# A change to a kernel

A Trainium2 kernel in raw Bass. Each change is traced through the code before it is run; then its result is given, and at the end why.

## The kernel

This version passes the check below. Parts that the changes do not touch are left out, as marked.

~~~python
import math
from contextlib import ExitStack
import concourse.bass as bass
from concourse import mybir
def vit_tower(nc, x, ln1_g, ln1_b, w_proj, b_proj, ln2_g, ln2_b, theta, w_comb, router,
              w_exp, out, slot_x):
    f32 = mybir.dt.float32
    f16 = mybir.dt.float16
    bf16 = mybir.dt.bfloat16
    i32 = mybir.dt.int32
    u32 = mybir.dt.uint32
    ALU = mybir.AluOpType
    ACT = mybir.ActivationFunctionType
    AX = mybir.AxisListType.X
    TILES, P, KT, TOKX = x.shape
    TOK = TOKX - 1
    ONE_Q = TOK // 32 * 32
    D = w_proj.shape[1]
    D2 = D - P
    KD = KT * P
    SEQ = 9
    IMGS = TOK // SEQ
    SPARE = 128
    NTOK = out.shape[0] - SPARE
    LAST = NTOK - (TILES - 1) * TOK
    Q = theta.shape[0]
    HEADS = 12
    DK = Q // HEADS
    HB = 4
    HA = HEADS // HB
    DX = DK + 1
    E, _, EW = w_exp.shape
    HID = 768
    W2 = 2 * HID
    BLK = 256
    STEPS = HID // BLK
    HT = BLK // P
    CHUNK = P
    MORE = (2 * NTOK - 1) // CHUNK
    CHUNKS = E + MORE
    ROW = D + (P - D2) + 2
    NP = 8
    PW = EW // NP
    STAGES = 7
    GROUPS = [(0, 3), (3, 5)]
    GN = 3
    POOL_FIRST = 50
    VEC_TILES = (1, 2, 4)
    EPS = 1e-5
    BIG = 512.0
    MAGIC = 1.5 * 2.0 ** 23
    TURN = 2 * math.pi
    ROOT_SEED = float(0x5F1FFFF9)
    ROOT = ((0.703952253, 0.703952253 * 2.38924456), (0.50000016, 1.50000048))
    EARLY = 4
    YB = 4
    PB = 4
    VEC_PIECES = tuple(range(52, 64))
    VEC_STEPS = (3, 5, 6, 8, 9, 11, 12, 14, 15, 16, 17, 18)
    def on_pool(n):
        return n not in VEC_PIECES
    def splits_of(n, pool):
        return sum(on_pool(i) == pool for i in range(n + 1))
    def splits(n):
        return splits_of(n, on_pool(n))
    def spread(ap, dim, n):
        shape = list(ap.shape)
        shape[dim] = n
        return ap.broadcast_to(shape)
    ctx = ExitStack()
    with ctx:
        def sb(name, shape, dt=f32):
            return ctx.enter_context(nc.sbuf_tensor(name, shape, dt))
        def sem(name):
            return ctx.enter_context(nc.semaphore(name))
        experts = sb("experts", [P, E * EW])
# ... lines 77 to 84 left out
        GS = 4
        NG = KT // GS
# ... lines 87 to 90 left out
        def carve(size, dt=f32):
            nonlocal at
            at += size
            assert at <= E * EW
            return flat[:, at - size:at].bitcast(dt)
# ... lines 96 to 113 left out
        before = sb("before", [P, P], bf16)
# ... lines 115 to 144 left out
        QP = TILES * HEADS * 32
        QT = GN * HA * TOK
        XN = 2 * GN * TOK
        LATER = 4 * ROW + 3 * CHUNK + 6 * BLK + YB * D
        SHARED = max(QP + QT + XN, LATER)
        shared = sb("shared", [P, SHARED])
        qp = shared[:, 0:QP].rearrange("p (t h d) -> p t h d", t=TILES, h=HEADS)
        qT = shared[:, QP:QP + QT].rearrange("p (i a t) -> p i a t", i=GN, a=HA)
        xnT = shared[:, QP + QT:QP + QT + XN].rearrange("p (k t n) -> p k t n", k=2, t=GN)
        PRB = HB * HA * TOK
        probs = flat[:, (E - 1) * EW:(E - 1) * EW + 2 * PRB].rearrange("p (i b a t) -> p i b a t", i=2, b=HB, a=HA)
        blanks = flat[:, EARLY * EW - MORE * ROW:EARLY * EW].rearrange("p (k w) -> p k w", k=MORE)
        csum = h1[:, 0, :]
        c1_row = h1[ONE_Q:TOKX, 1, :]
        pick_one = yy[ONE_Q:TOKX, 0, 0, 0:TOK]
        pvT = sb("pvT", [P, 2, HA, TOK])
        rden = sb("rden", [P, HEADS])
        o = sb("o", [P, GN, Q])
        oT = sb("oT", [Q, GN, TOK])
        xs = sb("xs", [P, TILES, 2, ROW])
        top = sb("top", [P, TILES, 8])
        logit = sb("logit", [P, TILES, E])
        topi = sb("topi", [P, TILES, 8], u32)
        gap = sb("gap", [P, TILES])
        gexp = sb("gexp", [P, TILES])
        wsel = sb("wsel", [P, 3, TILES])
        hot = sb("hot", [P, 2, TILES, E])
        either = sb("either", [P, TILES + 1, E], bf16)
        place = sb("place", [P, TILES + 1, E])
        val = sb("val", [P, TILES, E])
        slot_val = sb("slot_val", [P, TILES, E])
        full = sb("full", [P, E])
        HALF = E // 2
        cum = sb("cum", [P, 2, HALF + E])
        base = sb("base", [P, E])
        posm = sb("posm", [P, 2, TILES, E])
        posf = sb("posf", [P, 2, TILES])
        posi = sb("posi", [P, 2, TILES], u32)
        cmp = sb("cmp", [P, MORE, E])
        cexp = sb("cexp", [P, MORE])
        word = sb("word", [P, 1])
# ... lines 186 to 191 left out
        def reuse_shared(words, dt=f32):
            nonlocal at2
            at2 += words
            assert at2 <= SHARED
            return shared[:, at2 - words:at2].bitcast(dt)
# ... lines 197 to 209 left out
        PARTS = 2 * D
# ... lines 211 to 214 left out
        def picks(c):
            return picks3[:, c % PB] if c % PB < 3 else picks1
        BANK = 512
        ps = ctx.enter_context(nc.psum_tensor("ps", [P, 8 * BANK], f32))
        def pcol(b, off, n, rows=P):
            return ps[0:rows, b * BANK + off:b * BANK + off + n]
        Y_BANKS = (3, 6)
        GROUP_AT = (0, 2 * BANK)
        SPARE_AT = (BANK + 256, 2 * BANK + 456)
        XN_AT = ((3 * BANK, 4 * BANK), (5 * BANK, 5 * BANK + 2 * TOK))
        TURN_BANK = (7, 0, 1, 3, 2)
        HOME = (0, 1, 7, 2, 7)
        def group_of(t):
            return 0 if t < GROUPS[0][1] else 1
        def logit_at(t):
            return (3 if t < GROUPS[0][1] else 5) * BANK + BANK - TILES * E + t * E
        def emb_at(t):
            g = group_of(t)
            return GROUP_AT[g] + (t - GROUPS[g][0]) * 256
        def ssq_at(t):
            return (7 if t < GROUPS[0][1] else 2) * BANK + 500 + t
        def in_group(g, off, n, rows):
            return ps[0:rows, GROUP_AT[g] + off:GROUP_AT[g] + off + n]
        def in_bank(g, off, width, n):
            return ps[0:TOK, GROUP_AT[g]:GROUP_AT[g] + n * 256].rearrange("p (t c) -> p t c", c=256)[:, :, off:off + width]
        def scratch(g, n, off=0):
            return ps[0:TOK, SPARE_AT[g] + off:SPARE_AT[g] + off + n]
# ... lines 242 to 275 left out
        probs_ready = sem("probs_ready")
        pv_done = sem("pv_done")
        pvT_ready = sem("pvT_ready")
        back_done = sem("back_done")
        o_ready = sem("o_ready")
        oT_done = sem("oT_done")
        oT_ready = sem("oT_ready")
        proj_done = sem("proj_done")
        h1_kept = sem("h1_kept")
        xn_ready = sem("xn_ready")
        xs_ready = sem("xs_ready")
        parts_high = sem("parts_high")
        parts_ready = sem("parts_ready")
        picks_ready = sem("picks_ready")
        xnT_done = sem("xnT_done")
        xnT_ready = sem("xnT_ready")
        logits_done = sem("logits_done")
        gap_ready = sem("gap_ready")
        gexp_ready = sem("gexp_ready")
        hot_ready = sem("hot_ready")
        share_ready = sem("share_ready")
        either_ready = sem("either_ready")
        ranks_done = sem("ranks_done")
        place_ready = sem("place_ready")
        meta_ready = sem("meta_ready")
        meta_read = sem("meta_read")
        word_ready = sem("word_ready")
        scattered = sem("scattered")
        xc_in = [sem(f"xc_in{j}") for j in range(4)]
        xcT_done = sem("xcT_done")
        xh_ready = sem("xh_ready")
        xcT_ready = sem("xcT_ready")
        gu_done = sem("gu_done")
        act_ready = sem("act_ready")
        hid_ready = sem("hid_ready")
# ... lines 311 to 319 left out
        N_CONSTS = 7 * 16
        KC = KT // 4
        NSTEP = CHUNKS * STEPS
        def vec_ssq(t):
            return t in VEC_TILES
        def tiles_before(t):
            return sum(vec_ssq(i) == vec_ssq(t) for i in range(t))
        def wait_added(eng, t, j):
            if t < 0 or j < 1:
                return
            eng.wait_ge(sq_used_vec if vec_ssq(t) else sq_used_pool, (NG - 1) * tiles_before(t) + j)
        def wait_x(eng, t, j):
            if t == 0:
                eng.wait_ge(x0_in[j], 16)
            else:
                eng.wait_ge(x_in[t % 2], 16 * ((t + 1) // 2))
        def wait_split(eng, n):
            for pool in (True, False):
                if count := splits_of(n, pool):
                    eng.wait_ge(split_pool if pool else split_vec, count)
        def wait_rows(eng, c):
            d = c - E
            eng.wait_ge(xc_in[d % 4], 16 * (d // 4 + 1))
        def take_rest(eng, ops, n):
            e, j = divmod(n, NP)
            to = 2 * e * EW + j * PW
            eng.wait_ge(hi_done, n + 1)
            ops.tensor_tensor(lo_w[:, to + EW:to + EW + PW], stage[:, n % STAGES, :], hi_w[:, to:to + PW],
                              ALU.subtract).then_inc(split_pool if on_pool(n) else split_vec, 1)
        block = ctx.enter_context(nc.Block())
        @block.sync
        def _(sp):
            def load_pieces(n0, n1):
                for n in range(n0, n1):
                    e, j = divmod(n, NP)
                    k = n % STAGES
                    if n >= STAGES:
                        sp.wait_ge(split_pool if on_pool(n - STAGES) else split_vec, splits(n - STAGES))
                    sp.dma_start(stage[:, k, :], w_exp[e, :, j * PW:(j + 1) * PW]).then_inc(stage_in[k], 16)
            sp.dma_start(gcol[:, :], ln1_g).then_inc(gain_in, 16)
            wsrc = w_proj.rearrange("(p k) d -> p k d", p=P)
            for j in range(4):
                ks = slice(j * KC, (j + 1) * KC)
                sp.dma_start(wraw[:, ks, :], wsrc[:, ks, :]).then_inc(w_in[j], 16)
                sp.dma_start(xbuf[:, 0, ks, :], x[0, :, ks, :]).then_inc(x0_in[j], 16)
            sp.dma_start(bcol[:, :], ln1_b).then_inc(bias_in, 16)
            sp.dma_start(xbuf[:, 1], x[1]).then_inc(x_in[1], 16)
            for dst, src in ((theta_b, theta), (ln2g_b, ln2_g), (ln2b_b, ln2_b), (bproj_b, b_proj)):
                sp.dma_start(dst[:, :], spread(src.rearrange("(o n) -> o n", o=1), 0, P)).then_inc(consts_in, 16)
            sp.dma_start(wcomb[:, :], w_comb).then_inc(consts_in, 16)
            sp.dma_start(rt1[:, :], router[0:P, :]).then_inc(consts_in, 16)
            sp.dma_start(rt2[:, :], router[P:D, :]).then_inc(consts_in, 16)
            load_pieces(0, 2 * STAGES + 2)
            sp.wait_ge(blank_ready, 1)
            sp.dma_start(slot_x[E * CHUNK:CHUNKS * CHUNK, :].rearrange("(p k) w -> p k w", k=MORE), blanks).then_inc(blank_out, 16)
            sp.dma_start(out[NTOK:NTOK + SPARE, :], blanks[0:SPARE, 0, 0:D]).then_inc(blank_out, 16)
            load_pieces(2 * STAGES + 2, 50)
            sp.wait_ge(h1_kept, len(GROUPS))
            for a, n, rows in ((0, TILES - 1, TOK), (TILES - 1, 1, LAST)):
                sp.dma_start(out[a * TOK:a * TOK + n * rows, :].rearrange("(t p) d -> p t d", p=rows),
                             h1[0:rows, a:a + n, :]).then_inc(out_base, 16)
            load_pieces(50, NP * E)
            sp.wait_ge(scattered, 16 * 2 * TILES)
            for c in range(E, CHUNKS):
                d = c - E
                if d >= 4:
                    sp.wait_ge(y_out[(c - 4) % YB], 16 * ((c - 4) // YB + 1))
                sp.dma_start(xc[:, d % 4, :], slot_x[c * CHUNK:(c + 1) * CHUNK, :]).then_inc(xc_in[d % 4], 16)
            for j in range(YB):
                sp.wait_ge(y_out[j], 16 * (CHUNKS // YB))
        @block.gpsimd
        def _(pool):
            steps = [0]
            def link(ins):
                steps[0] += 1
                ins.then_inc(pchain, 1)
                pool.wait_ge(pchain, steps[0])
# ... lines 397 to 420 left out
            def square_adds(t):
# ... lines 422 to 426 left out
                g.tensor_tensor(acc[:, 0:2], acc[:, 0:2], acc[:, 2:4], ALU.add).then_inc(ssq_ready_pool, 1)
            def rests(n0, n1):
                for n in range(n0, n1):
                    if on_pool(n):
                        take_rest(pool, g, n)
            def low_parts(gr):
                t0, t1 = GROUPS[gr]
                pool.wait_ge(parts_high, gr + 1)
                g.tensor_tensor(parts[0:TOK, t0:t1, D:P + P], xs[0:TOK, t0:t1, 0, P:D], parts[0:TOK, t0:t1, P:D], ALU.subtract)
                g.tensor_tensor(parts[0:TOK, t0:t1, P + P:], xs[0:TOK, t0:t1, 0, 0:P], parts[0:TOK, t0:t1, 0:P],
                                ALU.subtract).then_inc(parts_ready, 1)
            square_adds(0)
            g.memset(blanks[:, :, :], 0.0)
            pool.wait_ge(pool_iota, 1)
            link(g.tensor_scalar(eighth[:, :], validi[:, 0:1], MORE / CHUNK, 0.5 * MORE / CHUNK - 0.5, ALU.mult, ALU.add))
            link(g.tensor_scalar(eighth[:, :], eighth[:, :], MAGIC, None, ALU.add))
            link(g.tensor_scalar(eighth[:, :], eighth[:, :], MAGIC, -float(CHUNK), ALU.subtract, ALU.mult))
            g.tensor_scalar(blanks[:, :, ROW - 2].bitcast(i32), spare_no[:, :], eighth[:, 0:1], None, ALU.add).then_inc(blank_ready, 1)
            rests(0, 9)
            square_adds(3)
            for t in range(TILES):
                for k in range(2):
                    g.iota(xs[:, t, k, ROW - 2:ROW - 1].bitcast(i32), pattern=[[0, 1]], base=t * TOK, channel_multiplier=1)
            rests(9, 43)
            low_parts(0)
            rests(43, 45)
            low_parts(1)
            rests(45, POOL_FIRST)
            pool.wait_ge(place_ready, 1)
            g.tensor_tensor(meta[0:TOK, :, :, 0], spread(row_no[0:TOK, :].rearrange("p (t o) -> p t o", o=1), 2, E),
                            place[0:TOK, 0:TILES, :], ALU.subtract)
            pool.wait_ge(share_ready, 1)
            link(g.tensor_tensor(wsel[0:TOK, 1, :], wsel[0:TOK, 0, :], gexp[0:TOK, :], ALU.mult))
            for k in range(2):
                last = g.tensor_tensor(wboth[0:TOK, k], hot[0:TOK, k], spread(wsel[0:TOK, k, :].rearrange("p (t o) -> p t o", o=1), 2, E), ALU.mult)
            link(last)
            link(g.tensor_tensor(wboth[0:TOK, 2], wboth[0:TOK, 0], wboth[0:TOK, 1], ALU.add))
            link(g.tensor_copy(meta[0:TOK, :, :, 1], wboth[0:TOK, 2]))
            link(g.tensor_tensor(wboth[0:TOK, 0], wboth[0:TOK, 2], meta[0:TOK, :, :, 1], ALU.subtract))
            g.tensor_scalar(meta[0:TOK, :, :, 2], wboth[0:TOK, 0], 4096.0, None, ALU.mult).then_inc(meta_ready, 1)
            def over(w):
                return spread(w.rearrange("p (o e) -> p o e", o=1), 1, TILES)
            link(g.tensor_scalar(full[:, :], place[:, TILES, :], 1.0 / CHUNK, -1.0 / CHUNK - 0.5 + 0.5 / CHUNK, ALU.mult, ALU.add))
            link(g.tensor_scalar(full[:, :], full[:, :], MAGIC, None, ALU.add))
            more, ends = cum[:, 0, HALF:], cum[:, 1, HALF:]
            link(g.tensor_scalar(base[:, :], full[:, :], MAGIC, 0.0, ALU.subtract, ALU.max))
            link(g.tensor_copy(more, base[:, :]))
            link(g.tensor_tensor(ends, more, cum[:, 0, HALF - 1:HALF - 1 + E], ALU.add))
            link(g.tensor_tensor(more, ends, cum[:, 1, HALF - 2:HALF - 2 + E], ALU.add))
            link(g.tensor_tensor(ends, more, cum[:, 0, HALF - 4:HALF - 4 + E], ALU.add))
            g.tensor_tensor(cmp[:, :, :], c_iota[:, :, :], spread(cum[:, 1:2, HALF:], 1, MORE), ALU.subtract)
            link(g.tensor_tensor(base[:, :], ends, base[:, :], ALU.subtract))
            g.tensor_scalar(cmp[:, :, :], cmp[:, :, :], 0.0, None, ALU.is_ge)
            link(g.tensor_scalar(base[:, :], base[:, :], float(CHUNK), None, ALU.mult))
            g.tensor_tensor(cmp[:, :, 0:4], cmp[:, :, 0:4], cmp[:, :, 4:8], ALU.add)
            link(g.tensor_tensor(base[:, :], base[:, :], away[:, :], ALU.add))
            g.tensor_tensor(cmp[:, :, 0:2], cmp[:, :, 0:2], cmp[:, :, 2:4], ALU.add)
            link(g.tensor_scalar(posm[0:TOK, 0], place[0:TOK, 0:TILES, :], float(CHUNK), None, ALU.is_ge))
# ... lines 485 to 503 left out
            link(last)
            def scatter_rows(n0, n1):
                for n in range(n0, n1):
                    t, k = divmod(n, 2)
                    rows = TOK if t < TILES - 1 else LAST
                    pool.indirect_dma_start(
                        out=slot_x, out_offset=bass.IndirectOffsetOnAxis(ap=posi[0:rows, k, t:t + 1], axis=0),
                        in_=xs[0:rows, t, k, :], in_offset=None).then_inc(scattered, 16)
            def add_out(c):
                pool.wait_ge(y_ready, c + 1)
                if c < E:
                    rows = slot_row[:, c:c + 1]
                else:
                    wait_rows(pool, c)
                    rows = xc[:, (c - E) % 4, ROW - 2:ROW - 1].bitcast(u32)
                if c:
                    pool.wait_ge(y_out[(c - 1) % YB], 16 * ((c - 1) // YB + 1))
                pool.indirect_dma_start(
                    out=out, out_offset=bass.IndirectOffsetOnAxis(ap=rows, axis=0),
                    in_=yc[:, c % YB, :], in_offset=None, compute_op=ALU.add).then_inc(y_out[c % YB], 16)
            pool.wait_ge(blank_out, 32)
            pool.wait_ge(xs_ready, len(GROUPS))
            pool.wait_ge(out_base, 32)
            rests(POOL_FIRST, 52)
            scatter_rows(0, 5)
            add_out(0)
            scatter_rows(5, 10)
            for c in range(1, CHUNKS):
                add_out(c)
        @block.scalar
        def _(sc):
            a = nc.scalar
            def squares(t, j0, j1):
                for j in range(j0, j1):
                    wait_x(sc, t, j * GS // KC)
                    if j == 0 and t >= 2:
                        sc.wait_ge(ssq_done, t - 1)
                    if j > 2:
                        wait_added(sc, t, j - 2)
                    elif j > 0:
                        wait_added(sc, t - 1, j + NG - 3)
                    dst = ssq[:, t % 2] if j == 0 else sq[:, ((NG - 1) * t + j) % 2]
                    a.activation(dst, xbuf[:, t % 2, j * GS:(j + 1) * GS, 0:TOK], ACT.Square).then_inc(sq_ready, 1)
            def high_parts(n0, n1):
                for n in range(n0, n1):
                    e, j = divmod(n, NP)
                    to = 2 * e * EW + j * PW
                    if n == NP * 2:
                        sc.wait_ge(csum_ready, 1)
                    if n == NP * (EARLY - 1):
                        sc.wait_ge(blank_out, 32)
                    if n == NP * EARLY:
                        sc.wait_ge(tok_done, TILES)
                        sc.wait_ge(ssq_done, TILES)
                        sc.wait_ge(vec_consts, 1)
                    sc.wait_ge(stage_in[n % STAGES], 16 * (n // STAGES + 1))
                    a.copy(hi_w[:, to:to + PW], stage[:, n % STAGES, :]).then_inc(hi_done, 1)
            def load_x(t):
                sc.wait_ge(tok_done, t - 1)
                sc.wait_ge(sq_ready, NG * (t - 1))
                sc.dma_start(xbuf[:, t % 2], x[t]).then_inc(x_in[t % 2], 16)
            def cosine(n, dst, left, turned):
                sc.wait_ge(left_ready, n + 1)
                a.activation(turned, left, ACT.Abs).then_inc(abs_ready, 1)
                sc.wait_ge(abs_ready, n + 1)
                a.activation(dst, turned, ACT.Sin, bias=halfpi[0:TOK, 0:1], scale=-TURN).then_inc(cos_ready, 1)
            def cosine_of(gr):
                t0, t1 = GROUPS[gr]
                near = in_bank(gr, 0, Q, t1 - t0)
                cosine(gr + 1, near, in_bank(gr, Q, Q, t1 - t0), near)
            def turned(t):
                sc.wait_ge(qT_done, t + 1)
                if t >= GN:
                    sc.wait_ge(scores_done, t - GN + 1)
                a.copy(qT[:, t % GN], pcol(TURN_BANK[t], 0, HA * TOK).rearrange("p (a t) -> p a t", a=HA)).then_inc(qT_ready, 1)
            def load_table(kind):
                a.activation(preload[:, :], halfpi[:, :], kind)
            def attend(t):
# ... lines 582 to 584 left out
                a.activation(probs[0:TOK, t % 2].rearrange("p b a t -> p b (a t)"),
                             ps[0:TOK, 3 * BANK:7 * BANK].rearrange("p (b n) -> p b n", b=HB)[:, :, 0:HA * TOK],
                             ACT.Exp, scale=DK ** -0.5).then_inc(probs_ready, 1)
            def weighed_out(t):
                sc.wait_ge(pv_done, t + 1)
                if t >= 2:
                    sc.wait_ge(back_done, t - 1)
                a.copy(pvT[:, t % 2], pcol(HOME[t], 0, HA * TOK).rearrange("p (a t) -> p a t", a=HA)).then_inc(pvT_ready, 1)
            def outputs(t):
                sc.wait_ge(oT_done, t + 1)
                if t >= GN:
                    sc.wait_ge(proj_done, 1)
                a.copy(oT[:, t % GN, :], pcol(HOME[t], 0, TOK, Q)).then_inc(oT_ready, 1)
            def keep_h1(g):
                t0, t1 = GROUPS[g]
                sc.wait_ge(xn_ready, g + 1)
                a.copy(h1[0:TOK, t0:t1, :], in_bank(g, 0, D, t1 - t0)).then_inc(h1_kept, 1)
            def rows(g):
                t0, t1 = GROUPS[g]
                n = t1 - t0
                sc.wait_ge(xn_ready, g + 1)
                sc.wait_ge(xnT_done, g + 1)
                if g:
                    sc.wait_ge(logits_done, g)
                for k, (at, rows_k) in enumerate(zip(XN_AT[g], (P, D2))):
                    last = a.copy(xnT[0:rows_k, k, 0:n, :], ps[0:rows_k, at:at + n * TOK].rearrange("p (t c) -> p t c", t=n))
                last.then_inc(xnT_ready, 1)
                a.copy(parts[0:TOK, t0:t1, 0:D], xs[0:TOK, t0:t1, 0, 0:D]).then_inc(parts_high, 1)
            def choice_copy(i):
                g, part_n = divmod(i, 3)
                t0, t1 = GROUPS[g]
                if part_n == 0:
                    a.copy(xs[0:TOK, t0:t1, 1, 0:D], xs[0:TOK, t0:t1, 0, 0:D])
                else:
                    ins = a.copy(xs[0:TOK, t0:t1, 2 - part_n, D:ROW - 2], xs[0:TOK, t0:t1, 0, P:D])
                    if part_n == 2:
                        ins.then_inc(xs_ready, 1)
# ... lines 622 to 624 left out
            for j in range(NG):
                squares(1, j, j + 1)
                if 3 <= j <= 5:
                    high_parts(j - 3, j - 2)
            high_parts(3, 4)
            sc.wait_ge(tok_done, 2)
            a.copy(c1_row, ps[ONE_Q:TOKX, emb_at(0):emb_at(0) + D]).then_inc(c1_ready, 1)
            load_x(3)
            high_parts(4, 5)
            for j in range(NG):
                squares(2, j, j + 1)
                if j in (3, 6):
                    high_parts(4 + j // 3, 5 + j // 3)
            theta_angle = [ps[0:TOK, 4 * BANK + i * Q:4 * BANK + (i + 1) * Q] for i in range(2)]
            cosine(0, ctheta[0:TOK, :], theta_angle[1], theta_angle[0])
            high_parts(7, 10)
            for j in range(NG):
                squares(3, j, j + 1)
                if j >= 2:
                    high_parts(8 + j, 9 + j)
                if j == 3:
                    load_x(4)
            squares(4, 0, 3)
            cosine_of(0)
            for j in range(3, NG):
                squares(4, j, j + 1)
                high_parts(13 + j, 14 + j)
            load_table(ACT.Exp)
            high_parts(21, 22)
            turned(0)
            turned(1)
            turned(2)
            high_parts(22, 24)
            attend(0)
            high_parts(24, 26)
            attend(1)
            weighed_out(0)
            high_parts(26, 27)
            attend(2)
            weighed_out(1)
            load_table(ACT.Sin)
            high_parts(27, 28)
            cosine_of(1)
            weighed_out(2)
            load_table(ACT.Exp)
            turned(3)
            turned(4)
            outputs(0)
            outputs(1)
            outputs(2)
            attend(3)
            high_parts(28, 30)
            attend(4)
            weighed_out(3)
            high_parts(30, 31)
            weighed_out(4)
            high_parts(31, 34)
            outputs(3)
            outputs(4)
            high_parts(34, 38)
            rows(0)
            keep_h1(0)
            high_parts(38, 42)
            rows(1)
            keep_h1(1)
            high_parts(42, 48)
            sc.wait_ge(gap_ready, 1)
            a.activation(gexp[0:TOK, :], gap[0:TOK, :], ACT.Exp).then_inc(gexp_ready, 1)
            load_table(ACT.Silu)
            high_parts(48, 50)
            def silu(n):
                sc.wait_ge(gu_done, n + 1)
                if n >= 2:
                    sc.wait_ge(hid_ready, n - 1)
                a.activation(act[:, n % 2, :], pcol(n % 3, 0, BLK), ACT.Silu).then_inc(act_ready, 1)
            def hidden_high(n):
                sc.wait_ge(hidT_done, n + 1)
                a.copy(hh[:, n % 2], pcol(4 + n % 2, 0, BLK).rearrange("p (h t) -> p h t", h=HT)).then_inc(hh_ready, 1)
            def rows_high(c):
                sc.wait_ge(xcT_done, c + 1)
                a.copy(x1h[:, c % 2], pcol(7, 0, 2 * CHUNK).rearrange("p (k t) -> p k t", k=2)).then_inc(xh_ready, 1)
                if c < E:
                    a.copy(x1l[:, c % 2, :], pcol(7, 2 * CHUNK, CHUNK)).then_inc(xcT_ready, 1)
            def finish(c):
                sc.wait_ge(down_done, c + 1)
                if c < E:
                    sc.wait_ge(meta_read, c + 1)
                    w = slot_w[:, 0, c:c + 1]
                else:
                    wait_rows(sc, c)
                    w = xc[:, (c - E) % 4, ROW - 1:ROW]
                if c >= YB:
                    sc.wait_ge(y_out[c % YB], 16 * (c // YB))
                a.activation(yc[:, c % YB, :], pcol(Y_BANKS[c % 2], 0, D), ACT.Copy, scale=w).then_inc(y_ready, 1)
            rows_high(0)
            high = 50
            for n in range(NSTEP):
                c, r = divmod(n, STEPS)
                silu(n)
                if n >= 1:
                    hidden_high(n - 1)
                if r == 1 and c + 1 < CHUNKS:
                    rows_high(c + 1)
                if r == 2 and c:
                    finish(c - 1)
                if n < 3 * len(GROUPS):
                    choice_copy(n)
                if n >= 2 and high < NP * E:
                    high_parts(high, high + 1)
                    high += 1
            hidden_high(NSTEP - 1)
            finish(CHUNKS - 1)
        @block.vector
        def _(dve):
            v = nc.vector
            steps = [0]
            def link(ins):
                steps[0] += 1
                ins.then_inc(vchain, 1)
                dve.wait_ge(vchain, steps[0])
            def rests(n0, n1):
                for n in range(n0, n1):
                    take_rest(dve, v, n)
            def mark(ins):
                steps[0] += 1
                ins.then_inc(vchain, 1)
            def root(g, step, unit=1.0):
                t0, t1 = GROUPS[g]
                n = t1 - t0
                vv, w = scratch(g, n), scratch(g, n, n)
# ... lines 755 to 770 left out
            def stats(g, src):
                t0, t1 = GROUPS[g]
                for t in range(t0, t1):
                    last = v.bn_stats(bns[0:TOK, t, :], src(t))
# ... lines 775 to 778 left out
            def gains(j):
                dve.wait_ge(w_in[j], 16)
                ks = slice(j * KC, (j + 1) * KC)
                v.tensor_tensor(gw[:, ks, 0:D], wraw[:, ks, :], spread(gcol[:, ks].rearrange("p (k o) -> p k o", o=1), 2, D),
                                ALU.mult).then_inc(gw_ready, 1)
# ... lines 784 to 818 left out
            def halve(t):
                wait_added(dve, t, NG - 1)
                v.tensor_tensor(ssq[:, t % 2, 0:2], ssq[:, t % 2, 0:2], ssq[:, t % 2, 2:4], ALU.add).then_inc(ssq_halved, 1)
            def square_add(t, j):
                total = pcol(5, 0, GS * TOK).rearrange("p (k t) -> p k t", k=GS)
                acc = ssq[:, t % 2]
                term = sq[:, ((NG - 1) * t + j) % 2]
                dve.wait_ge(sq_ready, NG * t + j + 1)
                wait_added(dve, t, j - 1)
                ins = v.tensor_tensor(total if j < NG - 1 else acc, acc if j == 1 else total, term, ALU.add)
                ins.then_inc(sq_used_vec, 1)
# ... lines 830 to 841 left out
            link(v.tensor_scalar(whole[0:TOK, 0, :], angle[0], MAGIC, None, ALU.add))
            v.scalar_tensor_tensor(angle[1], whole[0:TOK, 0, :], -MAGIC, angle[0], ALU.add, ALU.subtract).then_inc(left_ready, 1)
            for j in range(1, NG):
                square_add(2, j)
# ... lines 846 to 848 left out
            def front(g):
                t0, t1 = GROUPS[g]
                n = t1 - t0
                dve.wait_ge(tok_done, t1)
                dve.wait_ge(ssq_done, t1)
                nm, msq = (small[0:TOK, i, t0:t1] for i in range(2))
                emb = in_bank(g, 0, D + 1, n)
                own = lambda t, w=D: emb[:, t - t0, 0:w]
                row = lambda w: spread(w[0:TOK, :].rearrange("p (o d) -> p o d", o=1), 1, n)
                rest_of = range(t0 + 1, t1)
                def less_mean(t):
                    return v.scalar_tensor_tensor(own(t), c1[0:TOK, :], small[0:TOK, 0, t:t + 1], own(t), ALU.mult, ALU.add)
                def centred(t):
                    return v.scalar_tensor_tensor(own(t), own(t), mv[0:TOK, t, 0:1], ln2g_b[0:TOK, :], ALU.subtract, ALU.mult)
                link(v.tensor_copy(nm, emb[:, :, D]))
                mark(v.tensor_tensor(msq, emb[:, :, D], nm, ALU.mult))
                less_mean(t0)
                dve.wait_ge(vchain, steps[0])
                mark(v.scalar_tensor_tensor(scratch(g, n), ps[0:TOK, ssq_at(t0):ssq_at(t0) + n], EPS, msq, ALU.add, ALU.subtract))
                less_mean(t0 + 1)
                root(g, 1)
                if n > 2:
                    less_mean(t0 + 2)
                for step in range(2, 8):
                    root(g, step)
                dve.wait_ge(vchain, steps[0])
                for t in range(t0, t1):
                    last = v.scalar_tensor_tensor(own(t), own(t), rs[0:TOK, t:t + 1], c2[0:TOK, :], ALU.mult, ALU.add)
                link(last)
                stats(g, own)
                root(g, 0)
                centred(t0)
                root(g, 1)
                centred(t0 + 1)
                root(g, 2)
                if n > 2:
                    centred(t0 + 2)
                for step in range(3, 8):
                    root(g, step)
                dve.wait_ge(vchain, steps[0])
                for t in range(t0, t1):
                    last = v.scalar_tensor_tensor(h0[0:TOK, t, :], own(t), rs[0:TOK, t:t + 1], ln2b_b[0:TOK, :], ALU.mult, ALU.add)
                link(last)
                stats(g, lambda t: h0[0:TOK, t, :])
                for step in range(8):
                    root(g, step, 1.0 / TURN)
                dve.wait_ge(vchain, steps[0])
                for t in range(t0, t1):
                    last = v.tensor_scalar(own(t, Q), h0[0:TOK, t, 0:Q], mv[0:TOK, t, 0:1], rs[0:TOK, t:t + 1], ALU.subtract, ALU.mult)
                link(last)
                turns, left, near = in_bank(g, 0, Q, n), in_bank(g, Q, Q, n), whole[0:TOK, 0:n, :]
                link(v.tensor_scalar(near, turns, MAGIC, None, ALU.add))
                v.scalar_tensor_tensor(left, near, -MAGIC, turns, ALU.add, ALU.subtract).then_inc(left_ready, 1)
            def queries(g):
                t0, t1 = GROUPS[g]
                emb = in_bank(g, 0, D + 1, t1 - t0)
                own = lambda t, w: emb[:, t - t0, 0:w]
# ... lines 906 to 919 left out
            def normed(g):
                t0, t1 = GROUPS[g]
                n = t1 - t0
                dve.wait_ge(proj_done, g + 1)
                sums = in_bank(g, 0, D, n)
                link(v.tensor_tensor(sums, h0[0:TOK, t0:t1, :], sums, ALU.add))
                stats(g, lambda t: sums[:, t - t0, :])
                for step in range(8):
                    root(g, step)
                dve.wait_ge(vchain, steps[0])
                for t in range(t0, t1):
                    last = v.tensor_scalar(xs[0:TOK, t, 0, 0:D], sums[:, t - t0, :], mv[0:TOK, t, 0:1], rs[0:TOK, t:t + 1],
                                           ALU.subtract, ALU.mult)
                last.then_inc(xn_ready, 1)
            def choose(g):
                t0, t1 = GROUPS[g]
                n = t1 - t0
                dve.wait_ge(logits_done, g + 1)
                link(v.tensor_copy(logit[0:TOK, t0:t1, :], ps[0:TOK, logit_at(t0):logit_at(t0) + n * E].rearrange("p (t e) -> p t e", e=E)))
                for t in range(t0, t1):
                    last = v.max(top[0:TOK, t, :], logit[0:TOK, t, :])
                link(last)
                for t in range(t0, t1):
                    last = v.max_index(topi[0:TOK, t, :], top[0:TOK, t, :], logit[0:TOK, t, :])
                link(last)
                choice = ps[0:TOK, 7 * BANK + 2 * t0:7 * BANK + 2 * t1].rearrange("p (t k) -> p t k", k=2)
                first = ps[0:TOK, 7 * BANK + 2 * TILES + t0 * E:7 * BANK + 2 * TILES + t1 * E].rearrange("p (t e) -> p t e", e=E)
                link(v.tensor_scalar(choice, topi[0:TOK, t0:t1, 0:2], 1.0, None, ALU.add))
                v.tensor_tensor(first, e_valid[0:TOK, t0:t1], spread(choice[:, :, 0:1], 2, E), ALU.is_equal)
                link(v.tensor_tensor(hot[0:TOK, 1, t0:t1], e_valid[0:TOK, t0:t1], spread(choice[:, :, 1:2], 2, E), ALU.is_equal))
                v.tensor_tensor(either[0:TOK, t0:t1, :], first, hot[0:TOK, 1, t0:t1], ALU.add).then_inc(either_ready, 1)
                v.tensor_copy(hot[0:TOK, 0, t0:t1], first).then_inc(hot_ready, 1)
            def gap_of_top():
                dve.wait_ge(hot_ready, len(GROUPS))
                v.tensor_tensor(gap[0:TOK, :], top[0:TOK, :, 1], top[0:TOK, :, 0], ALU.subtract).then_inc(gap_ready, 1)
            front(0)
            for j in range(1, 3):
                square_add(4, j)
            queries(0)
            for j in range(3, NG):
                square_add(4, j)
            halve(4)
            front(1)
            weighed(0)
            queries(1)
            weighed(1)
            weighed(2)
            normed(0)
            weighed(3)
            weighed(4)
            normed(1)
            choose(0)
            choose(1)
            gap_of_top()
            def pick(c, val_c):
                if c >= PB:
                    dve.wait_ge(xcT_done, c - PB + 3)
                v.tensor_tensor(picks(c)[0:TOK], spread(slot1[0:TOK, :].rearrange("p (o c) -> p o c", o=1), 1, TILES),
                                spread(val_c, 2, CHUNK), ALU.is_equal).then_inc(picks_ready, 1)
            def shares():
                dve.wait_ge(gexp_ready, 1)
                link(v.tensor_scalar(wsel[0:TOK, 2, :], gexp[0:TOK, :], 1.0, None, ALU.add))
                v.reciprocal(wsel[0:TOK, 0, :], wsel[0:TOK, 2, :]).then_inc(share_ready, 1)
            dve.wait_ge(ranks_done, 1)
            te = TILES * E
            ranks = pcol(6, 0, te).rearrange("p (t e) -> p t e", e=E)
            chosen = ps[0:TOK, 6 * BANK + te + E:6 * BANK + 2 * te + E].rearrange("p (t e) -> p t e", e=E)
            dve.wait_ge(either_ready, len(GROUPS))
            link(v.scalar_tensor_tensor(chosen, ranks[0:TOK], 1.0, either[0:TOK, 0:TILES, :], ALU.add, ALU.mult))
            pick(0, chosen[:, :, 0:1])
            shares()
            v.tensor_copy(place[:, :, :].rearrange("p t e -> p (t e)"), pcol(6, 0, te + E)).then_inc(place_ready, 1)
            v.tensor_copy(slot_val[0:TOK], chosen)
            pick(1, chosen[:, :, 1:2])
            dve.wait_ge(picks_ready, 2)
            def gate(n):
                dve.wait_ge(act_ready, n + 1)
                if n >= 2:
                    dve.wait_ge(hidT_done, n - 1)
                v.tensor_tensor(hid[:, n % 2, :], act[:, n % 2, :], pcol(n % 3, BLK, BLK), ALU.mult).then_inc(hid_ready, 1)
            def hidden_low(n):
                dve.wait_ge(hh_ready, n + 1)
                v.tensor_tensor(hl[:, n % 2], pcol(4 + n % 2, 0, BLK).rearrange("p (h t) -> p h t", h=HT), hh[:, n % 2],
                                ALU.subtract).then_inc(hidT_ready, 1)
            def rows_low(c):
                dve.wait_ge(xh_ready, c + 1)
                v.tensor_tensor(x1l[:, c % 2, :], pcol(7, 0, CHUNK), x1h[:, c % 2, 0, :], ALU.subtract)
                v.tensor_tensor(x1h[D2:P, c % 2, 1, :], ps[D2:P, 7 * BANK + CHUNK:7 * BANK + 2 * CHUNK], x1h[D2:P, c % 2, 1, :],
                                ALU.subtract).then_inc(xcT_ready, 1)
            def slot_facts(c):
                dve.wait_ge(xcT_done, c + 3)
                dve.wait_ge(xcT_ready, c + 3)
                facts = pcol(7, 3 * CHUNK, 3)
                v.tensor_scalar(slot_row[:, c:c + 1], facts[:, 0:1], spare_id[:, 0:1], None, ALU.add)
                link(v.tensor_copy(slot_w[:, 1, c:c + 1], facts[:, 1:2]))
                v.scalar_tensor_tensor(slot_w[:, 0, c:c + 1], facts[:, 2:3], 1.0 / 4096, slot_w[:, 1, c:c + 1], ALU.mult, ALU.add).then_inc(meta_read, 1)
            for n in range(NSTEP):
                c, r = divmod(n, STEPS)
                gate(n)
                if n >= 1:
                    hidden_low(n - 1)
                if r == 1 and E <= c + 1 < CHUNKS:
                    rows_low(c + 1)
                if r == 1 and c + 2 < E:
                    pick(c + 2, slot_val[0:TOK, :, c + 2:c + 3])
                if r == 2 and 1 <= c <= E:
                    slot_facts(c - 1)
                if n in VEC_STEPS:
                    rests(52 + VEC_STEPS.index(n), 53 + VEC_STEPS.index(n))
            hidden_low(NSTEP - 1)
        @block.tensor
        def _(pe):
            mm = nc.tensor.matmul
            tr = nc.tensor.transpose
            def keep_busy(bank, n):
                for _ in range(n):
                    mm(pcol(bank, 0, BANK), before[:, :], spread(ones_b[:, :].rearrange("p (o c) -> p o c", o=1), 1, BANK // P),
                       start=True, stop=True)
            def keep_busy_by_fours(bank, n):
                for _ in range(n):
                    for b in range(HB):
                        r = slice(32 * b, 32 * b + 32)
                        mm(ps[r, bank * BANK:(bank + 1) * BANK], before[:, r],
                           spread(ones_b[:, :].rearrange("p (o c) -> p o c", o=1), 1, BANK // P), start=True, stop=True)
            def embed(t, k0, k1):
                m = TOKX if t == 0 else TOK
                dst = ps[0:m, emb_at(t):emb_at(t) + D + 1]
                for k in range(k0, k1):
                    if k % KC == 0 and (t == 0 or k == 0):
                        wait_x(pe, t, k // KC)
                        if t == 0:
# ... lines 1051 to 1065 left out
            def turn_queries(t):
                pe.wait_ge(q_ready, group_of(t) + 1)
                for i in range(HA):
                    src = qp[0:TOK, t, i * HB:(i + 1) * HB].rearrange("p h d -> p (h d)")
                    last = tr(pcol(TURN_BANK[t], i * TOK, TOK), src, ident[0:TOK, 0:TOK])
                last.then_inc(qT_done, 1)
# ... lines 1072 to 1098 left out
            def turn_back(t):
                pe.wait_ge(pvT_ready, t + 1)
                for i in range(HA):
                    last = tr(pcol(HOME[t], i * P, P, TOK), pvT[:, t % 2, i, :], ident[:, :])
                last.then_inc(back_done, 1)
            def turn_outputs(t):
                pe.wait_ge(o_ready, t + 1)
                tr(pcol(HOME[t], 0, TOK, Q), o[0:TOK, t % GN, :], ident[0:TOK, 0:TOK]).then_inc(oT_done, 1)
            def project(g):
                t0, t1 = GROUPS[g]
                pe.wait_ge(oT_ready, t1)
                for t in range(t0, t1):
                    last = mm(in_group(g, (t - t0) * 256, D, TOK), oT[:, t % GN, :], wcomb[:, :], start=True, stop=True)
                last.then_inc(proj_done, 1)
            def turn_normed(g):
                t0, t1 = GROUPS[g]
                pe.wait_ge(xn_ready, g + 1)
                for i in range(t1 - t0):
# ... lines 1117 to 1119 left out
            def route(g):
                t0, t1 = GROUPS[g]
                pe.wait_ge(xnT_ready, g + 1)
                for i in range(t1 - t0):
# ... lines 1124 to 1190 left out
            keep_busy_by_fours(6, 3)
            pe.wait_ge(either_ready, len(GROUPS))
            mm(pcol(6, 0, (TILES + 1) * E), before[:, :], either[:, :, :].rearrange("p t e -> p (t e)"), start=True, stop=False)
            for t in range(TILES):
# ... lines 1195 to 1197 left out
            def seat(c):
                for t in range(TILES):
                    rows = TOK if t < TILES - 1 else LAST
                    mm(pcol(7, 3 * CHUNK, 3), picks(c)[0:rows, t, :], meta[0:rows, t, c, :], start=t == 0, stop=t == TILES - 1)
            def turn_rows(c):
# ... lines 1203 to 1209 left out
                if c < E:
                    pe.wait_ge(picks_ready, c + 1)
                    pe.wait_ge(parts_ready, len(GROUPS))
                    for part_n in range(3):
                        for t in range(TILES):
# ... lines 1215 to 1228 left out
            TOP = 8 ** MORE - 1
            def offset(c):
                return c * 2 * EW if c < E else pe.snap(offs[c % 2], min_val=0, max_val=(E - 1) * 2 * EW)
            def part_w(which, off, col, n):
                w = hi_w if which == 0 else lo_w
                if isinstance(off, int):
                    at = off + which * EW + col
                    return w[:, at:at + n]
                return w[:, bass.ds(off + (which * EW + col), n)]
            def gate_up(n, off):
                c, r = divmod(n, STEPS)
                if n >= 3:
                    pe.wait_ge(hid_ready, n - 2)
                dst = pcol(n % 3, 0, 2 * BLK)
                k1, k2 = 2 * BLK * r, W2 + 2 * BLK * r
                mm(dst, x1h[:, c % 2, 0, :], part_w(0, off, k1, 2 * BLK), start=True, stop=False)
                mm(dst, x1h[:, c % 2, 0, :], part_w(1, off, k1, 2 * BLK), start=False, stop=False)
                mm(dst, x1l[:, c % 2, :], part_w(0, off, k1, 2 * BLK), start=False, stop=False)
                mm(dst, x1h[:, c % 2, 1, :], part_w(0, off, k2, 2 * BLK), start=False, stop=False)
                mm(dst, x1h[:, c % 2, 1, :], part_w(1, off, k2, 2 * BLK), start=False, stop=True).then_inc(gu_done, 1)
            def turn_hidden(n):
                pe.wait_ge(hid_ready, n + 1)
                if n >= 2:
                    pe.wait_ge(hidT_ready, n - 1)
                for h in range(HT):
                    last = tr(pcol(4 + n % 2, h * P, P), hid[:, n % 2, h * P:(h + 1) * P], ident[:, :])
                last.then_inc(hidT_done, 1)
            def down(n, off):
                c, r = divmod(n, STEPS)
                y = pcol(Y_BANKS[c % 2], 0, D)
                pe.wait_ge(hidT_ready, n + 1)
                if r == 0 and c >= 2:
                    pe.wait_ge(y_ready, c - 1)
                for h in range(HT):
                    k = r * HT + h
                    col = 2 * W2 + k * D
                    end = k == STEPS * HT - 1
                    mm(y, hh[:, n % 2, h, :], part_w(0, off, col, D), start=k == 0, stop=False)
                    mm(y, hh[:, n % 2, h, :], part_w(1, off, col, D), start=False, stop=False)
                    last = mm(y, hl[:, n % 2, h, :], part_w(0, off, col, D), start=False, stop=end)
                if r == STEPS - 1:
                    last.then_inc(down_done, 1)
            for n in range(NSTEP):
                c, r = divmod(n, STEPS)
                if r == 0:
                    if c < E:
                        wait_split(pe, NP * (c + 1) - 1)
                    if c == E:
                        pe.wait_ge(word_ready, 1)
# ... lines 1278 to 1283 left out
                if n >= 1:
                    turn_hidden(n - 1)
                if r == 1 and c + 1 < CHUNKS:
                    turn_rows(c + 1)
                if n >= 2:
                    down(n - 2, offset((n - 2) // STEPS))
            down(NSTEP - 2, offset(CHUNKS - 1))
            turn_hidden(NSTEP - 1)
            down(NSTEP - 1, offset(CHUNKS - 1))
def kernel(x, L0_tok_ln1_g, L0_tok_ln1_b, L0_tok_W_proj, L0_tok_b_proj, L0_tok_ln2_g, L0_tok_ln2_b,
           L0_attn_theta, L0_attn_W_combine, L0_ffn_router_w, L0_ffn_Wg, L0_ffn_Wu, L0_ffn_Wd):
# ... lines 1295 to 1297 left out
    P, PATCH, SEQ, IMGS, TILES, BLK = 128, 32, 9, 13, 5, 256
    x = np.asarray(x)
    B, C, H, W = x.shape
    tok = x.reshape(B, C, H // PATCH, PATCH, W // PATCH, PATCH).transpose(0, 2, 4, 3, 5, 1).reshape(B * SEQ, -1)
    K = tok.shape[1]
    KT = K // P
    TOK = IMGS * SEQ
# ... lines 1305 to 1309 left out
    E, HID, D = Wg.shape
# ... lines 1311 to 1324 left out
    args = [nc.dram_tensor(k, a.shape, mybir.dt.from_np(a.dtype), kind="ExternalInput").ap() for k, a in ins.items()]
    n_tok = B * SEQ
    chunks = E + (2 * n_tok - 1) // P
    args.append(nc.dram_tensor("out", (n_tok + 128, D), mybir.dt.float32, kind="ExternalOutput").ap())
    args.append(nc.dram_tensor("slot_x", (chunks * P, 2 * P + 2), mybir.dt.float32, kind="Internal").ap())
# ... lines 1330 to 1333 left out
~~~

## The check

Each version is built for the chip and then run in the instruction-level simulator with its race detector on. The run must end, and the outputs must be finite and agree with the reference within bounds. A version can fail by a data race, a semaphore race, a deadlock, NaN or inf, wrong values, a read of memory that it has not written, or a refusal by the build. The simulator fills memory that was never written with NaN and refuses most reads of bytes that still belong to an earlier tile.

## Change 1, to the kernel above

~~~diff
--- before.py
+++ after.py
@@ -44,7 +44,7 @@
     STAGES = 7
     GROUPS = [(0, 3), (3, 5)]
     GN = 3
-    POOL_FIRST = 50
+    POOL_FIRST = 52
     VEC_TILES = (1, 2, 4)
     EPS = 1e-5
     BIG = 512.0
@@ -56,7 +56,7 @@
     YB = 4
     PB = 4
     VEC_PIECES = tuple(range(52, 64))
-    VEC_STEPS = (3, 5, 6, 8, 9, 11, 12, 14, 15, 16, 17, 18)
+    VEC_STEPS = (8, 9, 11, 12, 14, 15, 16, 17, 18, 19, 20)
     def on_pool(n):
         return n not in VEC_PIECES
     def splits_of(n, pool):
@@ -165,7 +165,6 @@
         top = sb("top", [P, TILES, 8])
         logit = sb("logit", [P, TILES, E])
         topi = sb("topi", [P, TILES, 8], u32)
-        gap = sb("gap", [P, TILES])
         gexp = sb("gexp", [P, TILES])
         wsel = sb("wsel", [P, 3, TILES])
         hot = sb("hot", [P, 2, TILES, E])
@@ -290,7 +289,6 @@
         xnT_done = sem("xnT_done")
         xnT_ready = sem("xnT_ready")
         logits_done = sem("logits_done")
-        gap_ready = sem("gap_ready")
         gexp_ready = sem("gexp_ready")
         hot_ready = sem("hot_ready")
         share_ready = sem("share_ready")
@@ -447,11 +445,11 @@
             for t in range(TILES):
                 for k in range(2):
                     g.iota(xs[:, t, k, ROW - 2:ROW - 1].bitcast(i32), pattern=[[0, 1]], base=t * TOK, channel_multiplier=1)
-            rests(9, 43)
+            rests(9, 36)
             low_parts(0)
-            rests(43, 45)
+            rests(36, 39)
             low_parts(1)
-            rests(45, POOL_FIRST)
+            rests(39, 43)
             pool.wait_ge(place_ready, 1)
             g.tensor_tensor(meta[0:TOK, :, :, 0], spread(row_no[0:TOK, :].rearrange("p (t o) -> p t o", o=1), 2, E),
                             place[0:TOK, 0:TILES, :], ALU.subtract)
@@ -464,6 +462,7 @@
             link(g.tensor_copy(meta[0:TOK, :, :, 1], wboth[0:TOK, 2]))
             link(g.tensor_tensor(wboth[0:TOK, 0], wboth[0:TOK, 2], meta[0:TOK, :, :, 1], ALU.subtract))
             g.tensor_scalar(meta[0:TOK, :, :, 2], wboth[0:TOK, 0], 4096.0, None, ALU.mult).then_inc(meta_ready, 1)
+            rests(43, POOL_FIRST)
             def over(w):
                 return spread(w.rearrange("p (o e) -> p o e", o=1), 1, TILES)
             link(g.tensor_scalar(full[:, :], place[:, TILES, :], 1.0 / CHUNK, -1.0 / CHUNK - 0.5 + 0.5 / CHUNK, ALU.mult, ALU.add))
@@ -524,11 +523,12 @@
             pool.wait_ge(blank_out, 32)
             pool.wait_ge(xs_ready, len(GROUPS))
             pool.wait_ge(out_base, 32)
-            rests(POOL_FIRST, 52)
-            scatter_rows(0, 5)
+            scatter_rows(0, 6)
             add_out(0)
-            scatter_rows(5, 10)
-            for c in range(1, CHUNKS):
+            scatter_rows(6, 9)
+            add_out(1)
+            scatter_rows(9, 10)
+            for c in range(2, CHUNKS):
                 add_out(c)
         @block.scalar
         def _(sc):
@@ -684,14 +684,20 @@
             high_parts(34, 38)
             rows(0)
             keep_h1(0)
-            high_parts(38, 42)
+            high_parts(38, 40)
+            for i in range(3):
+                choice_copy(i)
             rows(1)
             keep_h1(1)
-            high_parts(42, 48)
-            sc.wait_ge(gap_ready, 1)
-            a.activation(gexp[0:TOK, :], gap[0:TOK, :], ACT.Exp).then_inc(gexp_ready, 1)
+            for i in range(3, 6):
+                choice_copy(i)
+            high_parts(40, 44)
+            sc.wait_ge(hot_ready, len(GROUPS))
+            for t in range(TILES):
+                last = a.activation(gexp[0:TOK, t:t + 1], top[0:TOK, t, 0:1], ACT.Exp, bias=top[0:TOK, t, 1:2], scale=-1.0)
+            last.then_inc(gexp_ready, 1)
             load_table(ACT.Silu)
-            high_parts(48, 50)
+            high_parts(44, 46)
             def silu(n):
                 sc.wait_ge(gu_done, n + 1)
                 if n >= 2:
@@ -717,7 +723,7 @@
                     sc.wait_ge(y_out[c % YB], 16 * (c // YB))
                 a.activation(yc[:, c % YB, :], pcol(Y_BANKS[c % 2], 0, D), ACT.Copy, scale=w).then_inc(y_ready, 1)
             rows_high(0)
-            high = 50
+            high = 46
             for n in range(NSTEP):
                 c, r = divmod(n, STEPS)
                 silu(n)
@@ -727,9 +733,7 @@
                     rows_high(c + 1)
                 if r == 2 and c:
                     finish(c - 1)
-                if n < 3 * len(GROUPS):
-                    choice_copy(n)
-                if n >= 2 and high < NP * E:
+                if high < NP * E:
                     high_parts(high, high + 1)
                     high += 1
             hidden_high(NSTEP - 1)
@@ -949,9 +953,6 @@
                 link(v.tensor_tensor(hot[0:TOK, 1, t0:t1], e_valid[0:TOK, t0:t1], spread(choice[:, :, 1:2], 2, E), ALU.is_equal))
                 v.tensor_tensor(either[0:TOK, t0:t1, :], first, hot[0:TOK, 1, t0:t1], ALU.add).then_inc(either_ready, 1)
                 v.tensor_copy(hot[0:TOK, 0, t0:t1], first).then_inc(hot_ready, 1)
-            def gap_of_top():
-                dve.wait_ge(hot_ready, len(GROUPS))
-                v.tensor_tensor(gap[0:TOK, :], top[0:TOK, :, 1], top[0:TOK, :, 0], ALU.subtract).then_inc(gap_ready, 1)
             front(0)
             for j in range(1, 3):
                 square_add(4, j)
@@ -970,7 +971,6 @@
             normed(1)
             choose(0)
             choose(1)
-            gap_of_top()
             def pick(c, val_c):
                 if c >= PB:
                     dve.wait_ge(xcT_done, c - PB + 3)
@@ -990,8 +990,9 @@
             shares()
             v.tensor_copy(place[:, :, :].rearrange("p t e -> p (t e)"), pcol(6, 0, te + E)).then_inc(place_ready, 1)
             v.tensor_copy(slot_val[0:TOK], chosen)
-            pick(1, chosen[:, :, 1:2])
-            dve.wait_ge(picks_ready, 2)
+            for c in range(1, PB):
+                pick(c, chosen[:, :, c:c + 1])
+            dve.wait_ge(picks_ready, PB)
             def gate(n):
                 dve.wait_ge(act_ready, n + 1)
                 if n >= 2:
@@ -1020,12 +1021,14 @@
                     hidden_low(n - 1)
                 if r == 1 and E <= c + 1 < CHUNKS:
                     rows_low(c + 1)
-                if r == 1 and c + 2 < E:
+                if r == 1 and PB <= c + 2 < E:
                     pick(c + 2, slot_val[0:TOK, :, c + 2:c + 3])
                 if r == 2 and 1 <= c <= E:
                     slot_facts(c - 1)
                 if n in VEC_STEPS:
                     rests(52 + VEC_STEPS.index(n), 53 + VEC_STEPS.index(n))
+                if n == VEC_STEPS[-1]:
+                    rests(63, 64)
             hidden_low(NSTEP - 1)
         @block.tensor
         def _(pe):
@@ -1257,6 +1260,8 @@
                 c, r = divmod(n, STEPS)
                 y = pcol(Y_BANKS[c % 2], 0, D)
                 pe.wait_ge(hidT_ready, n + 1)
+                if n == STEPS:
+                    pe.wait_ge(picks_ready, PB)
                 if r == 0 and c >= 2:
                     pe.wait_ge(y_ready, c - 1)
                 for h in range(HT):
~~~

### Trace

Step 1. The hunks, in order.
- `POOL_FIRST` goes 50 -> 52. `VEC_STEPS` becomes 11 steps, 8 to 20.
- Buffer `gap`, semaphore `gap_ready` and `gap_of_top` go.
- Pool: `rests` boundaries become 36/39/43, and `rests(43, 52)` runs after `meta_ready`. Scatters split 6/3/1 around `add_out(0)` and `add_out(1)`.
- Scalar: `choice_copy` moves before the loop. `gexp` comes from five activations on `top`. Pieces before the loop end at 45, then one per step from 46.
- Vector: picks 1, 2 and 3 read `chosen` (PSUM bank 6) before the loop. In-loop picks start at 4. Piece 63 is added at the last vector step.
- PE: `down(3)` waits `picks_ready` >= 4.

Step 2. Sizes. `STEPS` = 768/256 = 3. The `xs` copy needs P-D2 = D2, so D2 = 64, D = 192, ROW = 258. `NP * E` ends at piece 64 (`VEC_PIECES` stops at 63), so E = 8. The batch size is not printed. Loop steps 0 to 23 cover the eight first chunks in any case.

Step 3. Are all vector pieces still done? Indices 0..10 of `VEC_STEPS` give 52@8, 53@9, 54@11, 55@12, 56@14, 57@15, 58@16, 59@17, 60@18, 61@19, 62@20, and `rests(63, 64)` runs at 20. That is 12 increments of `split_vec`. PE at step 18 needs `wait_split(pe, 55)`: pool 52, vector 4, met by vector step 12. PE at step 21 needs vector 12. Vector step 20 needs `act_ready` 21, from `gate_up(20)`, which precedes step 21. Closed.

Step 4. Does the stage ring of 7 close a cycle? Scalar step n converts piece 46+n, which needs the split of piece 39+n.
- n=0: piece 46 needs 39, split in `rests(39, 43)` before the pool's `place_ready` wait.
- n=3: piece 49 needs 42, same block.
- n=4: piece 50 needs 43, split after `meta_ready`; hi_done 44 comes from `high_parts(40, 44)`.
- n=12: piece 58 needs 51. Piece 51 is converted at n=5.
- n=13: piece 59 needs 52, split at vector step 8.
- n=17: piece 63 needs 56, split at vector step 14.
Each need points to an earlier step.

Step 5. The pool before that. `low_parts(0)` needs `parts_high` 1, from `rows(0)` after piece 37; piece 37 needs split 30, inside `rests(9, 36)`. `rests(36, 39)` needs hi 39, from `high_parts(38, 40)`, whose loads need splits 31 and 32. `low_parts(1)` needs `rows(1)`, which waits on vector and PE only. `rests(39, 43)` needs hi 43, and piece 42 needs split 35. Scalar piece 43 needs split 36, and 45 needs 38; both precede. No cycle. SP loads 44..49 without `h1_kept`; pieces 50 on wait for two `keep_h1`, both before the loop.

Step 6. Can the pool be stuck in `rests(43, 52)`? Piece 51 is converted at scalar step 5, after `finish(0)`. That needs `down_done` 1 and `meta_read` 1. `slot_facts(0)` at vector step 5 needs `xcT_done` 3, from `turn_rows(2)` at PE step 4; its printed waits are `picks_ready` 3 and `parts_ready` 2. `meta_ready` is given before these rests. `word_ready` is first needed at PE step 24. The hidden part of `turn_rows` cannot be checked.

Step 7. Pool tail. `add_out(1)` waits `y_ready` 2 from scalar `finish(1)` at step 8, and `y_out[0]` 16 from `add_out(0)`. Neither uses `slot_x`, and the tenth scatter follows. SP reaches `scattered` after piece 63 is loaded, at vector step 14. `finish(4)` at step 17 needs `y_out[0]`, already possible. All ten scatters are still issued: 6 + 3 + 1. The removed `rests` stood between `link(last)` and the scatters; the link is itself a completion wait, so the offsets are complete.

Step 8. `choice_copy` moved. Copies 0..2 read `xs[.., 0, 0:D]` of group 0 after `xn_ready` 1 in `rows(0)`; copies 3..5 follow `xn_ready` 2. They write columns 0:192 of row copy 1 and 192:256 of both. The iota writes column 256. `low_parts` and the `parts` copy read 0:192 of row copy 0. No bytes meet. `xs_ready` still gets two increments, each after its group's other copies on the strict FIFO scalar queue.

Step 9. `gexp`. `ACT.Exp, bias=top[.., 1:2], scale=-1.0` on `top[.., 0:1]` gives exp(top1 - top0), the old value. The Trainium skill's ScalarE page gives func(scale * in + bias) and allows a per-partition pointer bias. `top` comes from `v.max`, followed by `link(last)` and later by `hot_ready`; the scalar engine waits for 2. Each column is written once and the last activation increments `gexp_ready`.

Step 10. Which orders went with the removed `hot_ready` wait on vector? Pool reads `hot` after `share_ready`. `shares` waits `gexp_ready`, which follows the scalar wait on `hot_ready` 2. So `hot` stays covered. `first` in bank 7 is read by the copy that gives `hot_ready`; PE `turn_rows(0)` waits `picks_ready`, a later increment of the FIFO vector queue. Printed code has no other use of `gap`.

Step 11. Bank 6. Picks 1..3 read `chosen` there. Could PE overwrite it? `Y_BANKS[1]` is 6, first written by `down(3)`, called at PE step 5. n == STEPS is 3, so `picks_ready` >= 4 is waited for before the `mm`, and the count is exactly four since pick 4 comes at vector step 7. The `place` and `slot_val` copies are earlier in vector order. Gate/up uses banks 0..2, turned hidden 4 and 5, rows 7. The added wait closes it for the printed writers.

Step 12. Picks 2 and 3 are written earlier. `picks(2)` is a fresh third of `picks3`; `picks(3)` is `picks1`, whose placement is left out. Every printed attention stage precedes `ranks_done`, but an alias cannot be excluded or assumed. Pick 4 reuses slot 0 and waits `xcT_done` 3, as its line says. PE waits c+1 in order, and slot_val is complete by `wait_ge(picks_ready, PB)`.

Step 13. Conversions and rests in the loop only move later relative to the old readers of expert regions; `finish`, `gate` and `hidden_low` are unchanged. PE reads of those regions stay behind `wait_split`.

Step 14. No fault follows from the printed lines. The riskiest new access is the read of `chosen` in bank 6 by picks 2 and 3, closed by `pe.wait_ge(picks_ready, PB)` in `down`. The remaining doubt is the hidden placement of `picks1`. A pass is forecast.

Verdict before the run: it passes the check (chance of passing: 84 in 100).

### Result

The version passed the check. It also gave the right result on a Trainium2 chip.

## Why change 1 passed

A near version deadlocked:

~~~text
DeadlockException: Deadlock detected!
simulate(): machine quiescent with 7 timeline(s) still parked — deadlock:
  Core 0: DVE waits for ACT, ACT waits for PE, PE waits for DVE.
  Core 0: DVE is stuck at I-1815 (TensorTensor, kernel.py:345): hi_done (Sem120) is 50 and must be >= 53. ACT I-981 (TensorCopy, kernel.py:559) would add 1, but comes 3 instructions after I-976, where ACT is stuck; 13 more instructions would add to it.
  Core 0: ACT is stuck at I-976 (TensorCopy, kernel.py:703): hidT_done (Sem184) is 4 and must be >= 5. PE I-2775 (Matmult, kernel.py:1252) would add 1, but comes 2 instructions after I-2773, where PE is stuck; 43 more instructions would add to it.
[cut]
~~~

From that version to this one:

~~~diff
--- before.py
+++ after.py
@@ -45,5 +45,5 @@
     GROUPS = [(0, 3), (3, 5)]
     GN = 3
-    POOL_FIRST = 50
+    POOL_FIRST = 52
     VEC_TILES = (1, 2, 4)
     EPS = 1e-5
@@ -57,5 +57,5 @@
     PB = 4
     VEC_PIECES = tuple(range(52, 64))
-    VEC_STEPS = (3, 5, 6, 8, 9, 11, 12, 14, 15, 16, 17, 18)
+    VEC_STEPS = (8, 9, 11, 12, 14, 15, 16, 17, 18, 19, 20)
     def on_pool(n):
         return n not in VEC_PIECES
@@ -524,9 +524,10 @@
             pool.wait_ge(xs_ready, len(GROUPS))
             pool.wait_ge(out_base, 32)
-            rests(POOL_FIRST, 52)
-            scatter_rows(0, 5)
+            scatter_rows(0, 6)
             add_out(0)
-            scatter_rows(5, 10)
-            for c in range(1, CHUNKS):
+            scatter_rows(6, 9)
+            add_out(1)
+            scatter_rows(9, 10)
+            for c in range(2, CHUNKS):
                 add_out(c)
         @block.scalar
@@ -684,8 +685,12 @@
             rows(0)
             keep_h1(0)
-            high_parts(38, 42)
+            high_parts(38, 40)
+            for i in range(3):
+                choice_copy(i)
             rows(1)
             keep_h1(1)
-            high_parts(42, 45)
+            for i in range(3, 6):
+                choice_copy(i)
+            high_parts(40, 44)
             sc.wait_ge(hot_ready, len(GROUPS))
             for t in range(TILES):
@@ -693,5 +698,5 @@
             last.then_inc(gexp_ready, 1)
             load_table(ACT.Silu)
-            high_parts(45, 46)
+            high_parts(44, 46)
             def silu(n):
                 sc.wait_ge(gu_done, n + 1)
@@ -729,7 +734,5 @@
                 if r == 2 and c:
                     finish(c - 1)
-                if 6 <= n < 6 + 3 * len(GROUPS):
-                    choice_copy(n - 6)
-                if n >= 1 and high < NP * E:
+                if high < NP * E:
                     high_parts(high, high + 1)
                     high += 1
@@ -1025,4 +1028,6 @@
                 if n in VEC_STEPS:
                     rests(52 + VEC_STEPS.index(n), 53 + VEC_STEPS.index(n))
+                if n == VEC_STEPS[-1]:
+                    rests(63, 64)
             hidden_low(NSTEP - 1)
         @block.tensor
~~~

The easiest break is the vector queue's wait in `take_rest`, `eng.wait_ge(hi_done, n + 1)`. It sits in the same in-order loop as `gate`. Scalar step k runs `hidden_high(k-1)`, which needs `hidT_done` k, hence `hid_ready` k from `gate(k-1)`. A vector rest at step s is therefore safe only if its piece is converted by scalar step s+1. This rule comes from the code.

In the near version 46 pieces precede the loop and `n >= 1` puts piece 52 at scalar step 7, while `VEC_STEPS` asks for it at vector step 3. The message fits: `hi_done` is 50 (pieces up to 49, step 4) and must be 53. ACT is at step 5 needing `hidT_done` 5, and PE likely waits for `hid_ready` 5, which only `gate(4)` gives.

Here `if high < NP * E` converts piece 52 at scalar step 6, and `VEC_STEPS = (8, 9, 11, ...` takes it at vector step 8. Later pairs hold too: 53 at 7 against 9, 62 at 16 and 63 at 17 against 20. With the near version's conversions, the new `VEC_STEPS` together with the added `rests(63, 64)` would do by this count (52 at 7 against 8, 63 at 18 against 20; not run). The 11 steps alone would leave piece 63 unsplit. The kernel before the change had 50 pieces ahead, so piece 52 fell at scalar step 4, exactly 3+1.

The trace in hindsight. The forecast was right, but the deciding check is missing. Steps 3 and 4 come nearest: step 3 lists 52@8 to 63@20 and tests them only against PE's `wait_split`. Step 4 tests scalar conversions against earlier splits. Neither asks whether `hi_done` 53 can arrive while the vector queue is held at step 8, which is the wait that deadlocked the near version.

The recounted ring pairs, the 12 vector increments, `finish(1)` at step 8 and pick 4 at step 7 all agree with the code.

Step 6 rested on the hidden part of `turn_rows`, and step 12 on the hidden placement of `picks1`. The simulator pass shows no race or deadlock from either in that run, and the chip run gave the right result.

To carry over. When conversions and the rests that consume them are rescheduled in loops on two in-order engines, compare for each piece the producer's step with the consumer's step, including the return path through the third engine. Here the scalar step may be at most one past the vector step, and not past it where the PE step of the same number as the scalar step waits in `wait_split` for that piece. Where that scalar step runs `finish` for one of the first `E` chunks before the conversion, it may not be past it at all, since `meta_read` comes from `slot_facts` in the vector step of the same number.
